# A change to a kernel

A Trainium2 kernel in raw Bass. Each change is traced through the code before it is run; then its result is given, and at the end why.

## The inputs

From the reference program:

~~~python
kernel_name = 'mk_prb_d1_jaxref_r4_1e84d6'
_drawn_inputs = setup_inputs
def setup_inputs(seed: int=0):
    np.random.seed(seed)
    _w = jnp.asarray
    def _L0_attn_setup():
        import jax, jax.numpy as jnp
        import numpy as np
        N_HEADS = 16
        HEAD_DIM = 64
        ROPE_THETA = 10000.0
        EPS = 1e-06
        def _rmsnorm(x, w):
            rms = jnp.sqrt(jnp.mean(jnp.square(x), axis=-1, keepdims=True) + EPS)
            return x / rms * w
        def _rope(x, cos, sin):
            x1, x2 = jnp.split(x, 2, axis=-1)
            return jnp.concatenate([x1 * cos - x2 * sin, x1 * sin + x2 * cos], axis=-1)
        key = jax.random.key(seed)
        ks = jax.random.split(key, 3)
        B, T, C = (2, 512, 256)
        x = jax.random.normal(ks[0], (B, T, C), dtype=jnp.float32)
        wqkv = jax.random.normal(ks[1], (3 * N_HEADS * HEAD_DIM, C), dtype=jnp.float32) * C ** (-0.5)
        wo = jax.random.normal(ks[2], (C, N_HEADS * HEAD_DIM), dtype=jnp.float32) * (N_HEADS * HEAD_DIM) ** (-0.5)
        q_norm_w = jnp.ones((HEAD_DIM,), dtype=jnp.float32)
        k_norm_w = jnp.ones((HEAD_DIM,), dtype=jnp.float32)
        return {'x': x, 'wqkv': wqkv, 'wo': wo, 'q_norm_w': q_norm_w, 'k_norm_w': k_norm_w}
    _L0_attn_in = _L0_attn_setup()
    def _L0_ffn_setup():
        import jax, jax.numpy as jnp
        import numpy as np
        B, S, H, E = (2, 2048, 256, 8)
        SCALE = 0.5
        key = jax.random.key(seed)
        k1, k2 = jax.random.split(key)
        x = jax.random.normal(k1, (B, S, H), dtype=jnp.float32)
        gate_w = jax.random.normal(k2, (E, H), dtype=jnp.float32) * 0.02
        coeff = SCALE * (1.0 + 0.05 * jnp.arange(E, dtype=jnp.float32))
        expert_w = coeff[:, None, None] * jnp.eye(H, dtype=jnp.float32)
        return {'x': x, 'gate_w': gate_w, 'expert_w': expert_w}
    _L0_ffn_in = _L0_ffn_setup()
    _d = {'L0_attn_x': _L0_attn_in['x'], 'L0_attn_wqkv': _L0_attn_in['wqkv'], 'L0_attn_wo': _L0_attn_in['wo'], 'L0_attn_q_norm_w': _L0_attn_in['q_norm_w'], 'L0_attn_k_norm_w': _L0_attn_in['k_norm_w'], 'L0_ffn_gate_w': _L0_ffn_in['gate_w'], 'L0_ffn_expert_w': _L0_ffn_in['expert_w']}
    _x0 = _d['L0_attn_x']
    _d['L0_attn_x'] = jax.random.normal(jax.random.fold_in(jax.random.key(seed), 1), (16, 512, 256), dtype=_x0.dtype)
    del _x0
    return _d
def setup_inputs(seed=0):
    import zlib
    import numpy as np
    out = dict(_drawn_inputs(seed))
    spreads = {'L0_attn_q_norm_w': (1.0, 0.6), 'L0_attn_k_norm_w': (1.0, 0.6)}
    factors = {}
    for name, (base, spread) in spreads.items():
        noise = np.random.default_rng([zlib.crc32(name.encode()), seed]).standard_normal(out[name].shape)
        drawn = base * np.exp(spread * noise) if base else spread * noise
        out[name] = jnp.asarray(drawn.astype(out[name].dtype))
    for name, factor in factors.items():
        out[name] = (out[name] * factor).astype(out[name].dtype)
    return out
~~~

## The kernel

This version passes the check below.

~~~python
from contextlib import ExitStack
import numpy as np
import concourse.bass as bass
from concourse import mybir
from concourse.alu_op_type import AluOpType as ALU
ACT = mybir.ActivationFunctionType
AX = mybir.AxisListType
F32 = mybir.dt.float32
F32R = mybir.dt.float32r
BF16 = mybir.dt.bfloat16
U32 = mybir.dt.uint32
P = 128
HEADS = 16
D = 64
HEADS_OF_PAIR = 2
PAIRS = HEADS // HEADS_OF_PAIR
SCALE = D ** -0.5
RMS_EPS = 1e-6
LN_EPS = 1e-5
MASKED = -1e30
TERMS = ((0, 0), (0, 1), (1, 0))
class Banks:
    def __init__(self, qkv, qt=None, kt=None, ot=None, proj=None, exp=None, xt=None):
        self.qkv, self.qt, self.kt, self.ot = qkv, qt, kt, ot
        self.proj, self.exp, self.xt = proj, exp, xt
PAIR_BANKS = Banks(qkv=(2, 1, 0, 1), ot=2, exp=(0, 2, 1, 0), qt=2, kt=0)
LAST_PAIR_BANKS = Banks(exp=(2, 1, 0, 1), ot=2, xt=(0, 2), qkv=(0, 2, 0, 2), proj=(0, 1), qt=2, kt=0)
OWN_OT = Banks(qkv=None, ot=2)
QKV_STEPS = {0: 0, 1: 1, 2: 2, 3: 3}
EXPERT_STEPS = {4: 0, 5: 1, 8: 2}
LAST_EXPERT_STEPS = {0: 0, 1: 1, 2: 2, 3: 3}
XT_STEP = 4
QK_STEP = 8
CHOOSE_STEP = 2
PROJECT_STEP = 5
LAST_QKV_STEPS = {5: 0, 6: 1, 7: 2, 8: 3}
STATS_STEPS = {0: (0, 1), 1: (2, 3)}
NORM_STEP = 2
OT_STEP = 2
ITEMS = [(h, i) for i in (1, 3, 2, 0) for h in range(2)]
STEPS = len(ITEMS) + 2
BY_ACT = (0, 2, 3, 4, 6)
class Seen:
    def __init__(self, eng):
        self.eng, self.n = eng, {}
    def __call__(self, sem, by=1):
        self.n[sem] = self.n.get(sem, 0) + by
        return self.n[sem]
    def settle(self):
        for sem, n in self.n.items():
            self.eng.sem_inc(sem, -n)
        self.n = {}
def block_program(nc, x, wqkv_t, wo_t, norm_w, rope_cos, rope_sin, expert_t, out):
    B, T, C = x.shape
    NT = T // P
    NC = C // P
    E = expert_t.shape[2]
    NI = HEADS_OF_PAIR * NT
    PW = 2 * D
    assert PW == P and E == PAIRS and C == 2 * P and T == 512
    x_rows = x.rearrange("b (t p) c -> b p t c", p=P)
    out_rows = out.rearrange("b (t p) c -> b p t c", p=P)
    with ExitStack() as ctx:
        def sb(name, shape, dt=F32):
            return ctx.enter_context(nc.sbuf_tensor(name, shape, dt))
        def sem(name):
            return ctx.enter_context(nc.semaphore(name))
        w_qkv = sb("w_qkv", [P, 2, NC, E + PAIRS * 3 * PW], F32R)
        w_exp = sb("w_exp", [P, 2, NC, E, C], F32R)
        w_out = sb("w_out", [P, 2, PAIRS, C], F32R)
        t_cos = sb("t_cos", [P, NT, 2, D])
        t_sin = sb("t_sin", [P, NT, 2, D])
        nw = sb("nw", [P, 2, D])
        ident = sb("ident", [P, P])
        ident_b = sb("ident_b", [P, P], BF16)
        mask_b = sb("mask_b", [P, P], BF16)
        expert_no = sb("expert_no", [P, E])
        expert_no_i = sb("expert_no_i", [P, E], mybir.dt.int32)
        neg_half = sb("neg_half", [P, NT])
        xin = sb("xin", [P, NT, C])
        xn = sb("xn", [P, NT, C])
        out_sb = xn
        res = sb("res", [P, NT, C])
        acc = sb("acc", [P, NT, C])
        xn_t = sb("xn_t", [P, 2, NC, T], F32R)
        o_t = sb("o_t", [P, 2, PAIRS, T], F32R)
        ln_stat = sb("ln_stat", [P, NT, 6])
        ln_mv = sb("ln_mv", [P, NT, 2])
        ln_ve = sb("ln_ve", [P, NT])
        ln_rstd = sb("ln_rstd", [P, NT])
        top = sb("top", [P, NT, 8])
        top_i = sb("top_i", [P, NT, 8], U32)
        chosen = sb("chosen", [P, NT])
        onehot = sb("onehot", [P, NT, E])
        scores_g = sb("scores_g", [P, NT, E])
        work = sb("work", [P, 4, NT * 2 * PW])
        qk = work[:, 0, :].rearrange("p (t n) -> p t n", t=NT)
        qk_cos = work[:, 1, :].rearrange("p (t n) -> p t n", t=NT)
        qk_sin = work[:, 2, :].rearrange("p (t n) -> p t n", t=NT)
        qk_rot = work[:, 3, :].rearrange("p (t n) -> p t n", t=NT)
        qk_sq = sb("qk_sq", [P, 2, 4, D + 1])
        v = sb("v", [P, 2, NT, PW])
        ss = sb("ss", [P, NT, 4])
        rms_inv = sb("rms_inv", [P, NT, 4])
        q_scale = sb("q_scale", [P, NT, 2])
        q_t = sb("q_t", [P, 2, T], F32R)
        k_t = sb("k_t", [P, 2, T], F32R)
        prob = sb("prob", [P, 2, T])
        prob_t = sb("prob_t", [P, 2, T])
        neg_max = sb("neg_max", [P, NT, 2])
        bias = sb("bias", [P, NT, 2])
        row_sum = sb("row_sum", [P, NT, 2])
        row_inv = sb("row_inv", [P, NT, 2])
        o_rows = sb("o_rows", [P, NT, PW])
        ps_g = [ctx.enter_context(nc.psum_tensor(f"ps_g{i}", [P, 512], F32)) for i in range(3)]
        ps_s = [ctx.enter_context(nc.psum_tensor(f"ps_s{i}", [P, 512], F32)) for i in range(2)]
        ps_p = [ctx.enter_context(nc.psum_tensor(f"ps_p{i}", [P, 512], F32)) for i in range(2)]
        ps_o = ctx.enter_context(nc.psum_tensor("ps_o", [P, 512], F32))
        s_consts_dve = sem("s_consts_dve")
        s_iota_dve = sem("s_iota_dve")
        s_pool_self = sem("s_pool_self")
        s_masks_pe = sem("s_masks_pe")
        s_weights_pe = sem("s_weights_pe")
        w_loaded = [sem(f"w_loaded{i}") for i in range(2)]
        s_w_free = sem("s_w_free")
        s_x_loaded = sem("s_x_loaded")
        s_x_free = sem("s_x_free")
        s_var_pool = sem("s_var_pool")
        s_rstd_dve = sem("s_rstd_dve")
        s_xn_pe = sem("s_xn_pe")
        s_xn_pool = sem("s_xn_pool")
        s_res_dve = sem("s_res_dve")
        s_xt_act = sem("s_xt_act")
        s_xt_hi_dve = sem("s_xt_hi_dve")
        s_gate_dve = sem("s_gate_dve")
        s_qkv_act = sem("s_qkv_act")
        s_qk_dve = sem("s_qk_dve")
        s_sq_free = sem("s_sq_free")
        s_products_pool = sem("s_products_pool")
        s_ss_pool = sem("s_ss_pool")
        s_rot_pe = sem("s_rot_pe")
        s_qk_t_act = sem("s_qk_t_act")
        s_qk_hi_dve = sem("s_qk_hi_dve")
        s_scores_dve = sem("s_scores_dve")
        s_bias_act = sem("s_bias_act")
        s_prob_pe = sem("s_prob_pe")
        s_pt_act = sem("s_pt_act")
        s_pt_dve = sem("s_pt_dve")
        s_prob_t_act = sem("s_prob_t_act")
        s_prob_t_dve = sem("s_prob_t_dve")
        s_expert_dve = sem("s_expert_dve")
        s_o_dve = sem("s_o_dve")
        s_o_pe = sem("s_o_pe")
        s_ot_act = sem("s_ot_act")
        s_ot_hi_dve = sem("s_ot_hi_dve")
        s_proj_dve = sem("s_proj_dve")
        s_dve_self = sem("s_dve_self")
        s_out_ready = sem("s_out_ready")
        s_out_stored = sem("s_out_stored")
        s_out_last = sem("s_out_last")
        g_free = [sem(f"g_free{i}") for i in range(3)]
        block = ctx.enter_context(nc.Block())
        def batches(eng, batch):
            with eng.Fori(0, B - 1) as b:
                batch(b, False)
            batch(B - 1, True)
        def pairs(eng, pair, seen):
            pair(0, "first", PAIRS - 1, 1, 0)
            seen.settle()
            with eng.Fori(0, PAIRS // 2 - 1) as n:
                pair(n * 2 + 1, "inner", n * 2, n * 2 + 2, 1)
                pair(n * 2 + 2, "inner", n * 2 + 1, n * 2 + 3, 0)
                seen.settle()
            pair(PAIRS - 1, "last", PAIRS - 2, 0, 1)
            seen.settle()
        def gate_cols(hp):
            return E if isinstance(hp, int) and hp == 0 else 0
        def plan(kind, last):
            if kind != "last":
                return PAIR_BANKS, EXPERT_STEPS, QKV_STEPS
            return LAST_PAIR_BANKS, LAST_EXPERT_STEPS, {} if last else LAST_QKV_STEPS
        chunk = 2 * P * NT * 2
        staged = work[:, :, :].rearrange("p a n -> p (a n)")
        def weight_chunks():
            cols = PAIRS * 3 * PW // 2
            for c in range(NC):
                for at, n in ((0, E + cols), (E + cols, cols)):
                    yield w_qkv[:, :, c, at:at + n], wqkv_t[:, c, at:at + n]
            for c in range(NC):
                yield (w_exp[:, :, c, :, :].rearrange("p a e n -> p a (e n)"),
                       expert_t[:, c, :, :].rearrange("p e n -> p (e n)"))
            yield (w_out[:, :, :, :].rearrange("p a h n -> p a (h n)"), wo_t.rearrange("p h n -> p (h n)"))
        @block.sync
        def _(sp):
            seen = Seen(sp)
            for dst, src in ((xin[:, :, :], x_rows[0]), (nw[:, :, :], norm_w), (t_cos[:, :, 0, :], rope_cos),
                             (t_sin[:, :, 0, :], rope_sin)):
                sp.dma_start(dst, src).then_inc(s_consts_dve, 16)
            for n, (dst, src) in enumerate(weight_chunks()):
                if n >= 2:
                    sp.wait_ge(s_w_free, seen(s_w_free))
                at = (n % 2) * chunk
                sp.dma_start(staged[:, at:at + src.free_size()], src).then_inc(w_loaded[n % 2], 16)
            sp.sem_inc(s_out_stored, 16)
            seen.settle()
            def batch(b, last):
                if not last:
                    sp.wait_ge(s_x_free, seen(s_x_free))
                    sp.dma_start(xin[:, :, :], x_rows[b + 1]).then_inc(s_x_loaded, 16)
                sp.wait_ge(s_out_ready, seen(s_out_ready))
                sp.dma_start(out_rows[b], out_sb[:, :, :]).then_inc(s_out_last if last else s_out_stored, 16)
                seen.settle()
            batches(sp, batch)
            sp.wait_ge(s_out_last, 16)
        @block.gpsimd
        def _(pool):
            seen = Seen(pool)
            pool.memset(ident[:, :], 0.0)
            pool.memset(ident_b[:, :], 0.0)
            pool.memset(mask_b[:, :], 0.0)
            pool.memset(neg_half[:, :], -0.5)
            pool.memset(qk_sq[:, :, :, D:D + 1], D * RMS_EPS)
            pool.iota(expert_no_i[:, :], [[1, E]], base=0, channel_multiplier=0).then_inc(s_pool_self, 1)
            pool.wait_ge(s_pool_self, seen(s_pool_self))
            for m in (ident, ident_b):
                pool.affine_select(out=m[:, :], in_=m[:, :], compare_op=ALU.not_equal, fill=1.0,
                                   base=0, pattern=[[-1, P]], channel_multiplier=1)
            pool.affine_select(out=mask_b[:, :], in_=mask_b[:, :], compare_op=ALU.is_ge, fill=MASKED,
                               base=0, pattern=[[-1, P]], channel_multiplier=1).then_inc(s_masks_pe, 1)
            pool.tensor_copy(expert_no[:, :], expert_no_i[:, :]).then_inc(s_iota_dve, 1)
            def layernorm():
                pool.wait_ge(s_var_pool, seen(s_var_pool))
                pool.tensor_tensor(ln_rstd[:, :], ln_ve[:, :], neg_half[:, :], ALU.pow).then_inc(s_rstd_dve, 1)
                pool.wait_ge(s_xn_pool, seen(s_xn_pool))
                pool.tensor_tensor(res[:, :, :], xin[:, :, :], xn[:, :, :], ALU.add).then_inc(s_res_dve, 1)
            def rotate_next():
                for t in range(NT):
                    cos, sin, rot = [y[:, t, :].rearrange("p (h two d) -> p h two d", two=2, d=D // 2)
                                     for y in (qk_cos, qk_sin, qk_rot)]
                    pool.wait_ge(s_products_pool, seen(s_products_pool))
                    for a in range(2):
                        pool.tensor_tensor(rot[:, :, a, :], cos[:, :, a, :], sin[:, :, 1 - a, :], ALU.add)
                    pool.wait_ge(s_ss_pool, seen(s_ss_pool))
                    pool.tensor_tensor(rms_inv[:, t, :], ss[:, t, :], neg_half[:, :], ALU.pow)\
                        .then_inc(s_pool_self, 1)
                    pool.wait_ge(s_pool_self, seen(s_pool_self))
                    k_rot = qk_rot[:, t, PW:].rearrange("p (h d) -> p h d", d=D)
                    r = pool.tensor_tensor(k_rot, k_rot, rms_inv[:, t, 2:4].unsqueeze(2).to_broadcast([P, 2, D]), ALU.mult)
                r.then_inc(s_rot_pe, 1)
            layernorm()
            rotate_next()
            seen.settle()
            def batch(b, last):
                def pair(hp, kind, hp_prev, hp_next, slot):
                    if kind == "last" and last:
                        return
                    if kind == "last":
                        layernorm()
                    rotate_next()
                pairs(pool, pair, seen)
            batches(pool, batch)
        @block.scalar
        def _(act):
            seen = Seen(act)
            def take_xt(g):
                for c in range(NC):
                    act.wait_ge(s_xt_act, seen(s_xt_act))
                    act.activation(xn_t[:, 0, c, :], ps_g[g.xt[c]][:, :], ACT.Copy).then_inc(s_xt_hi_dve, 1)
            def take_qkv(t, hp, slot, g):
                gate = gate_cols(hp)
                ps = ps_g[g.qkv[t]][:, gate:]
                act.wait_ge(s_qkv_act, seen(s_qkv_act))
                act.activation(qk[:, t, :], ps[:, 0:2 * PW], ACT.Copy).then_inc(s_qk_dve, 1)
                if t >= 2:
                    act.wait_ge(s_sq_free, seen(s_sq_free))
                act.activation(qk_sq[:, t % 2, :, 0:D], ps[:, 0:2 * PW].rearrange("p (n d) -> p n d", d=D), ACT.Square).then_inc(s_qk_dve, 1)
                if gate:
                    act.activation(scores_g[:, t, :], ps_g[g.qkv[t]][:, 0:E], ACT.Copy).then_inc(s_gate_dve, 1)
                act.activation(v[:, slot, t, :], ps[:, 2 * PW:3 * PW], ACT.Copy).then_inc(g_free[g.qkv[t]], 1)
            def take_qk(g):
                for dst, i in ((k_t, g.kt), (q_t, g.qt)):
                    act.wait_ge(s_qk_t_act, seen(s_qk_t_act))
                    act.activation(dst[:, 0, :], ps_g[i][:, :], ACT.Copy).then_inc(s_qk_hi_dve, 1)
            def take_ot(hp, g):
                act.wait_ge(s_ot_act, seen(s_ot_act))
                act.activation(o_t[:, 0, hp, :], ps_g[g.ot][:, :], ACT.Copy).then_inc(s_ot_hi_dve, 1)
            def softmax(m):
                h, i = ITEMS[m]
                w = (i + 1) * P
                act.wait_ge(s_bias_act, seen(s_bias_act))
                act.activation(prob[:, m % 2, 0:w], ps_s[m % 2][:, 0:w], ACT.Exp, bias=bias[:, i, h:h + 1],
                               scale=q_scale[:, i, h:h + 1], accum_out=row_sum[:, i, h:h + 1]).then_inc(s_prob_pe, 1)
            def take_pt(m):
                w = (ITEMS[m][1] + 1) * P
                act.wait_ge(s_pt_act, seen(s_pt_act))
                act.activation(prob_t[:, m % 2, 0:w], ps_p[m % 2][:, 0:w], ACT.Copy).then_inc(s_prob_t_act, 1)
            take_xt(LAST_PAIR_BANKS)
            for t in range(NT):
                take_qkv(t, 0, 0, LAST_PAIR_BANKS)
            take_qk(LAST_PAIR_BANKS)
            seen.settle()
            def batch(b, last):
                def pair(hp, kind, hp_prev, hp_next, slot):
                    g, _, qkv_steps = plan(kind, last)
                    softmax(0)
                    softmax(1)
                    for step in range(STEPS):
                        if step - 1 in BY_ACT:
                            take_pt(step - 1)
                        if step % 2 == 0 and 0 < step < NI:
                            softmax(step)
                            softmax(step + 1)
                        if kind == "last" and not last and step == XT_STEP:
                            take_xt(g)
                        if step in qkv_steps:
                            take_qkv(qkv_steps[step], hp_next, 1 - slot, g)
                        if kind != "first" and step == OT_STEP:
                            take_ot(hp_prev, g)
                        if kind != "last" and step == QK_STEP:
                            take_qk(g)
                    if kind == "last":
                        take_ot(hp, OWN_OT)
                        if not last:
                            take_qk(g)
                pairs(act, pair, seen)
            batches(act, batch)
        @block.tensor
        def _(pe):
            seen = Seen(pe)
            known_free = set()
            def bank(i):
                if i in known_free:
                    known_free.remove(i)
                else:
                    pe.wait_ge(g_free[i], seen(g_free[i]))
                return ps_g[i]
            def know_free(i):
                pe.wait_ge(g_free[i], seen(g_free[i]))
                known_free.add(i)
            def product(ps, lhs, rhs, parts=range(NC), last_part=NC - 1):
                for c in parts:
                    for a, b in TERMS:
                        r = pe.matmul(ps, lhs(a, c), rhs(b, c), start=(c == 0 and (a, b) == TERMS[0]),
                                      stop=(c == last_part and (a, b) == TERMS[-1]))
                return r
            def tile(t):
                return slice(t * P, (t + 1) * P)
            def transpose_xn(g):
                pe.wait_ge(s_xn_pe, seen(s_xn_pe))
                for c in range(NC):
                    ps = bank(g.xt[c])
                    for t in range(NT):
                        r = pe.transpose(ps[:, tile(t)], xn[:, t, tile(c)], ident[:, :])
                    r.then_inc(s_xt_act, 1)
            def qkv(t, hp, g):
                gate = gate_cols(hp)
                product(bank(g.qkv[t])[:, 0:gate + 3 * PW], lambda a, c: xn_t[:, a, c, tile(t)],
                        lambda b, c: w_qkv[:, b, c, bass.ds(hp * (3 * PW) + (E - gate), gate + 3 * PW)])\
                    .then_inc(s_qkv_act, 1)
            def expert(t, hp, g):
                product(bank(g.exp[t])[:, 0:C], lambda a, c: xn_t[:, a, c, tile(t)],
                        lambda b, c: w_exp[:, b, c, hp, :]).then_inc(s_expert_dve, 1)
            def transpose_o(g):
                pe.wait_ge(s_o_pe, seen(s_o_pe))
                ps = bank(g.ot)
                for t in range(NT):
                    r = pe.transpose(ps[:, tile(t)], o_rows[:, t, :], ident[:, :])
                r.then_inc(s_ot_act, 1)
            def project(t, ps, parts):
                return product(ps[:, (t % 2) * C:(t % 2 + 1) * C], lambda a, c: o_t[:, a, c, tile(t)],
                               lambda b, c: w_out[:, b, c, :], parts, PAIRS - 1)
            def output(g, last):
                ps = bank(g.proj[0])
                project(0, ps, range(0, PAIRS // 2))
                transpose_o(OWN_OT)
                project(0, ps, range(PAIRS // 2, PAIRS - 1))
                know_free(OWN_OT.ot)
                project(0, ps, range(PAIRS - 1, PAIRS))
                project(1, ps, range(PAIRS)).then_inc(s_proj_dve, 1)
                ps = ps_g[g.proj[1]]
                project(2, ps, range(PAIRS - 1, PAIRS))
                project(3, ps, range(0, PAIRS // 2))
                if not last:
                    transpose_qk(g)
                project(3, ps, range(PAIRS // 2, PAIRS)).then_inc(s_proj_dve, 1)
            def transpose_qk(g):
                pe.wait_ge(s_rot_pe, seen(s_rot_pe))
                for n, i in ((1, g.kt), (0, g.qt)):
                    ps = bank(i)
                    for t in range(NT):
                        r = pe.transpose(ps[:, tile(t)], qk_rot[:, t, tile(n)], ident[:, :])
                    r.then_inc(s_qk_t_act, 1)
            def scores(m):
                i = ITEMS[m][1]
                w = (i + 1) * P
                for n, (a, b) in enumerate(TERMS):
                    for h in range(HEADS_OF_PAIR):
                        rows = slice(h * D, (h + 1) * D)
                        pe.matmul(ps_s[h][:, 0:w], q_t[rows, a, tile(i)], k_t[rows, b, 0:w],
                                  start=(n == 0), stop=(n == 2))
                for h in range(HEADS_OF_PAIR):
                    pe.matmul(ps_s[h][:, tile(i)], ident_b[:, :], mask_b[:, :], start=False, stop=True,
                              skip_group_check=True).then_inc(s_scores_dve, 1)
            def transpose_probs(m):
                pe.wait_ge(s_prob_pe, seen(s_prob_pe))
                for j in range(ITEMS[m][1] + 1):
                    r = pe.transpose(ps_p[m % 2][:, tile(j)], prob[:, m % 2, tile(j)], ident[:, :])
                r.then_inc(s_pt_act if m in BY_ACT else s_pt_dve, 1)
            def values(m, slot):
                h, i = ITEMS[m]
                ready = s_prob_t_act if m in BY_ACT else s_prob_t_dve
                pe.wait_ge(ready, seen(ready))
                at = i * PW + h * D
                for j in range(i + 1):
                    r = pe.matmul(ps_o[:, at:at + D], prob_t[:, m % 2, tile(j)], v[:, slot, j, h * D:(h + 1) * D],
                                  start=(j == 0), stop=(j == i))
                return r
            for i in range(3):
                pe.sem_inc(g_free[i], 1)
            pe.wait_ge(s_masks_pe, seen(s_masks_pe))
            pe.wait_ge(s_weights_pe, seen(s_weights_pe))
            transpose_xn(LAST_PAIR_BANKS)
            for i in LAST_PAIR_BANKS.xt:
                know_free(i)
            for t in range(NT):
                qkv(t, 0, LAST_PAIR_BANKS)
            transpose_qk(LAST_PAIR_BANKS)
            seen.settle()
            def batch(b, last):
                def pair(hp, kind, hp_prev, hp_next, slot):
                    g, expert_steps, qkv_steps = plan(kind, last)
                    known_free.clear()
                    know_free(g.qt)
                    if kind == "first":
                        know_free(g.kt)
                    scores(0)
                    for step in range(STEPS):
                        if kind != "last" and step == QK_STEP:
                            transpose_qk(g)
                        if 1 <= step <= NI:
                            transpose_probs(step - 1)
                        if step % 2 == 0 and 0 < step < NI:
                            scores(step)
                        if step in expert_steps:
                            expert(expert_steps[step], hp, g)
                        if kind == "last" and step == PROJECT_STEP:
                            project(2, bank(g.proj[1]), range(PAIRS - 1))
                        if kind == "last" and not last and step == XT_STEP + 1:
                            for i in g.xt:
                                know_free(i)
                        if step in qkv_steps:
                            qkv(qkv_steps[step], hp_next, g)
                        if kind != "first" and step == OT_STEP:
                            transpose_o(g)
                        if step >= 2:
                            r = values(step - 2, slot)
                        if kind == "last" and not last and step == XT_STEP:
                            transpose_xn(g)
                    r.then_inc(s_o_dve, 1)
                    if kind == "last":
                        output(g, last)
                    else:
                        expert(NT - 1, hp, g)
                pairs(pe, pair, seen)
            batches(pe, batch)
        @block.vector
        def _(dve):
            seen = Seen(dve)
            def own(r):
                r.then_inc(s_dve_self, 1)
                dve.wait_ge(s_dve_self, seen(s_dve_self))
            def row_stats(tiles):
                for t in tiles:
                    r = dve.bn_stats(ln_stat[:, t, :], xin[:, t, :])
                return r
            def variances(r):
                own(r)
                for t in range(NT):
                    r = dve.bn_aggr(ln_mv[:, t, :], ln_stat[:, t, :])
                own(r)
                dve.tensor_scalar(ln_ve[:, :], ln_mv[:, :, 1], LN_EPS, None, ALU.add).then_inc(s_var_pool, 1)
            def normalise_x():
                dve.wait_ge(s_rstd_dve, seen(s_rstd_dve))
                for t in range(NT):
                    r = dve.tensor_scalar(xn[:, t, :], xin[:, t, :], ln_mv[:, t, 0:1], ln_rstd[:, t:t + 1],
                                          ALU.subtract, ALU.mult)
                r.then_inc(s_xn_pe, 1)
                dve.drain().then_inc(s_xn_pool, 1)
            def take_xt(g):
                for c in range(NC):
                    dve.wait_ge(s_xt_hi_dve, seen(s_xt_hi_dve))
                    dve.tensor_tensor(xn_t[:, 1, c, :], ps_g[g.xt[c]][:, :], xn_t[:, 0, c, :].bitcast(F32), ALU.subtract)\
                        .then_inc(g_free[g.xt[c]], 1)
            def choose():
                dve.wait_ge(s_gate_dve, seen(s_gate_dve, NT))
                for t in range(NT):
                    r = dve.max(top[:, t, :], scores_g[:, t, :])
                own(r)
                for t in range(NT):
                    r = dve.max_index(top_i[:, t, :], top[:, t, :], scores_g[:, t, :])
                own(r)
                own(dve.tensor_copy(chosen[:, :], top_i[:, :, 0]))
                for t in range(NT):
                    r = dve.tensor_scalar(onehot[:, t, :], expert_no[:, :], chosen[:, t:t + 1], None, ALU.is_equal)
                own(r)
            def rope_products(t):
                dve.wait_ge(s_qk_dve, seen(s_qk_dve))
                src = qk[:, t, :].rearrange("p (n h d) -> p n h d", n=2, h=2)
                for dst, table in ((qk_cos, t_cos), (qk_sin, t_sin)):
                    r = dve.tensor_tensor(dst[:, t, :].rearrange("p (n h d) -> p n h d", n=2, h=2), src,
                                          table[:, t, :, :].unsqueeze(2).to_broadcast([P, 2, 2, D]), ALU.mult)
                r.then_inc(s_products_pool, 1)
                dve.wait_ge(s_qk_dve, seen(s_qk_dve))
                r = dve.tensor_reduce(ss[:, t, :], qk_sq[:, t % 2, :, :], AX.X, ALU.add)
                r.then_inc(s_ss_pool, 1)
                if t < 2:
                    dve.drain().then_inc(s_sq_free, 1)
            def take_qk(g):
                for dst, i in ((k_t, g.kt), (q_t, g.qt)):
                    dve.wait_ge(s_qk_hi_dve, seen(s_qk_hi_dve))
                    dve.tensor_tensor(dst[:, 1, :], ps_g[i][:, :], dst[:, 0, :].bitcast(F32), ALU.subtract)\
                        .then_inc(g_free[i], 1)
                dve.tensor_scalar(q_scale[:, :, :], rms_inv[:, :, 0:2], SCALE * D, None, ALU.mult)
            def row_max(m):
                h, i = ITEMS[m]
                dve.wait_ge(s_scores_dve, seen(s_scores_dve))
                own(dve.tensor_reduce(neg_max[:, i, h:h + 1], ps_s[m % 2][:, 0:(i + 1) * P], AX.X, ALU.max, negate=True))
                dve.tensor_tensor(bias[:, i, h:h + 1], neg_max[:, i, h:h + 1], q_scale[:, i, h:h + 1], ALU.mult)\
                    .then_inc(s_bias_act, 1)
            def take_pt(m):
                w = (ITEMS[m][1] + 1) * P
                dve.wait_ge(s_pt_dve, seen(s_pt_dve))
                dve.tensor_copy(prob_t[:, m % 2, 0:w], ps_p[m % 2][:, 0:w]).then_inc(s_prob_t_dve, 1)
            def take_ot(hp, g):
                dve.wait_ge(s_ot_hi_dve, seen(s_ot_hi_dve))
                dve.tensor_tensor(o_t[:, 1, hp, :], ps_g[g.ot][:, :], o_t[:, 0, hp, :].bitcast(F32), ALU.subtract)\
                    .then_inc(g_free[g.ot], 1)
            def take_expert(t, hp, first, g):
                dve.wait_ge(s_expert_dve, seen(s_expert_dve))
                dve.scalar_tensor_tensor(acc[:, t, :], ps_g[g.exp[t]][:, 0:C], onehot[:, t, bass.ds(hp, 1)],
                                         res[:, t, :] if first else acc[:, t, :], ALU.mult, ALU.add)\
                    .then_inc(g_free[g.exp[t]], 1)
            def invert_sums():
                dve.wait_ge(s_o_dve, seen(s_o_dve))
                own(dve.reciprocal(row_inv[:, :, :], row_sum[:, :, :]))
            def normalise():
                dve.tensor_tensor(o_rows[:, :, :].rearrange("p t (h d) -> p (t h) d", d=D),
                                  ps_o[:, :].rearrange("p (n d) -> p n d", d=D),
                                  row_inv[:, :, :].rearrange("p t h -> p (t h)").unsqueeze(2).to_broadcast([P, NI, D]),
                                  ALU.mult).then_inc(s_o_pe, 1)
            def output(last, g):
                if last:
                    dve.wait_ge(s_out_stored, seen(s_out_stored, 16))
                else:
                    dve.wait_ge(s_res_dve, seen(s_res_dve))
                for half in range(2):
                    dve.wait_ge(s_proj_dve, seen(s_proj_dve))
                    rows = slice(2 * half, 2 * half + 2)
                    dve.tensor_tensor(out_sb[:, rows, :], ps_g[g.proj[half]][:, :].rearrange("p (t c) -> p t c", c=C),
                                      acc[:, rows, :], ALU.add).then_inc(g_free[g.proj[half]], 1)
                    if half == 0 and not last:
                        take_qk(g)
                dve.drain().then_inc(s_out_ready, 1)
                if not last:
                    dve.drain().then_inc(s_x_free, 1)
            dve.wait_ge(s_consts_dve, seen(s_consts_dve, 64))
            variances(row_stats(range(NT)))
            normalise_x()
            for table in (t_cos, t_sin):
                own(dve.tensor_copy(table[:, :, 1, :], table[:, :, 0, :]))
                for t in range(NT):
                    dve.tensor_tensor(table[:, t, :, :], table[:, t, :, :], nw[:, :, :], ALU.mult)
            for n, (dst, src) in enumerate(weight_chunks()):
                dve.wait_ge(w_loaded[n % 2], seen(w_loaded[n % 2], 16))
                w = staged[:, (n % 2) * chunk:(n % 2) * chunk + src.free_size()]
                own(dve.tensor_copy(dst[:, 0, :], w))
                dve.tensor_tensor(dst[:, 1, :], w, dst[:, 0, :].bitcast(F32), ALU.subtract).then_inc(s_w_free, 1)
            dve.drain().then_inc(s_weights_pe, 1)
            take_xt(LAST_PAIR_BANKS)
            for t in range(NT):
                rope_products(t)
            take_qk(LAST_PAIR_BANKS)
            dve.wait_ge(s_iota_dve, seen(s_iota_dve))
            dve.wait_ge(s_res_dve, seen(s_res_dve))
            dve.drain().then_inc(s_x_free, 1)
            row_max(0)
            row_max(1)
            seen.settle()
            def batch(b, last):
                def pair(hp, kind, hp_prev, hp_next, slot):
                    g, expert_steps, qkv_steps = plan(kind, last)
                    if kind == "last" and not last:
                        dve.wait_ge(s_x_loaded, seen(s_x_loaded, 16))
                    for step in range(STEPS):
                        m = step - 1
                        if 0 <= m < NI and m not in BY_ACT:
                            take_pt(m)
                        if step % 2 == 0 and 0 < step < NI:
                            row_max(step)
                            row_max(step + 1)
                        if kind != "last" and step == QK_STEP:
                            take_qk(g)
                        if step - 1 in qkv_steps and step < STEPS - 1:
                            rope_products(qkv_steps[step - 1])
                        if step in expert_steps:
                            take_expert(expert_steps[step], hp, kind == "first", g)
                        if kind == "last" and not last:
                            if step in STATS_STEPS:
                                r = row_stats(STATS_STEPS[step])
                            if step == max(STATS_STEPS):
                                variances(r)
                            if step == NORM_STEP:
                                dve.wait_ge(s_out_stored, seen(s_out_stored, 16))
                                normalise_x()
                            if step == XT_STEP:
                                take_xt(g)
                        if kind != "first" and step == OT_STEP:
                            take_ot(hp_prev, g)
                        if kind == "first" and step == CHOOSE_STEP:
                            choose()
                    if kind == "last":
                        invert_sums()
                        normalise()
                        if not last:
                            rope_products(NT - 1)
                        take_ot(hp, OWN_OT)
                        output(last, g)
                        if not last:
                            row_max(0)
                            row_max(1)
                    else:
                        invert_sums()
                        row_max(0)
                        row_max(1)
                        normalise()
                        take_expert(NT - 1, hp, kind == "first", g)
                pairs(dve, pair, seen)
            batches(dve, batch)
def rope_tables(T, half):
    f = np.float32
    expo = (np.arange(0, 2 * half, 2, dtype=f) / f(2 * half)).astype(np.float64)
    inv = (1.0 / (10000.0 ** expo).astype(f).astype(np.float64)).astype(f)
    ang = (np.arange(T, dtype=f)[:, None] * inv).astype(np.float64)
    return np.cos(ang).astype(f), np.sin(ang).astype(f)
def kernel(**inputs):
    import concourse.bacc as bacc
    from concourse.bass_utils import run_bass_kernel_spmd
    x = np.ascontiguousarray(inputs["L0_attn_x"])
    B, T, C = x.shape
    nt, ncp = T // P, C // P
    wqkv = np.asarray(inputs["L0_attn_wqkv"])
    wqkv_t = wqkv.reshape(3, PAIRS, 2 * D, ncp, P).transpose(4, 3, 1, 0, 2).reshape(P, ncp, PAIRS * 6 * D)
    wo_t = np.asarray(inputs["L0_attn_wo"]).reshape(C, PAIRS, 2 * D).transpose(2, 1, 0)
    gate_w = np.asarray(inputs["L0_ffn_gate_w"])
    gate_t = gate_w.reshape(-1, ncp, P).transpose(2, 1, 0)
    wqkv_t = np.concatenate([gate_t, wqkv_t], axis=2)
    expert_t = np.asarray(inputs["L0_ffn_expert_w"]).reshape(-1, C, ncp, P).transpose(3, 2, 0, 1)
    norm_w = np.stack([np.asarray(inputs["L0_attn_q_norm_w"]), np.asarray(inputs["L0_attn_k_norm_w"])])
    norm_w = np.broadcast_to(norm_w, (P, 2, D))
    cos, sin = rope_tables(T, D // 2)
    rope_cos = np.concatenate([cos, cos], 1).reshape(nt, P, D).transpose(1, 0, 2)
    rope_sin = np.concatenate([sin, -sin], 1).reshape(nt, P, D).transpose(1, 0, 2)
    arrays = {
        "x": x, "wqkv_t": wqkv_t, "wo_t": wo_t, "norm_w": norm_w, "rope_cos": rope_cos, "rope_sin": rope_sin,
        "expert_t": expert_t,
    }
    arrays = {f"in_{k}": np.ascontiguousarray(a) for k, a in arrays.items()}
    nc = bacc.Bacc("TRN2", target_bir_lowering=False, num_devices=1)
    args = [nc.dram_tensor(k, a.shape, mybir.dt.from_np(a.dtype), kind="ExternalInput").ap() for k, a in arrays.items()]
    args.append(nc.dram_tensor("out", x.shape, F32, kind="ExternalOutput").ap())
    block_program(nc, *args)
    r = run_bass_kernel_spmd(nc, [arrays], core_ids=[0])
    return r.results[0]["out"]
~~~

## The check

Each version is built for the chip and then run in the instruction-level simulator with its race detector on. The run must end, and the outputs must be finite and agree with the reference within bounds. A version can fail by a data race, a semaphore race, a deadlock, NaN or inf, wrong values, a read of memory that it has not written, or a refusal by the build. The simulator fills memory that was never written with NaN and refuses most reads of bytes that still belong to an earlier tile. The race detector takes semaphore waits and drains, with what follows from them, as order. Queue order serves between TensorE's matmuls and transposes, except in the row-tile case below; on another engine it does not order a compute instruction's write after an earlier compute instruction's read, whatever the distance. It also counts as data races, when nothing orders them, two engines on one PSUM bank and 32-partition quadrant, reads included; two matmuls from different row tiles of one tiling mode into one bank and quadrant; and two Pool instructions in which different Q7 cores both read or both write the same 16 partitions, the cores being counted from each operand's start partition. A wait on an engine's compute instruction covers its earlier compute instructions. Most reads of SBUF or PSUM bytes last written under another tensor's name are refused, padding included.

## Change 1, to the kernel above

~~~diff
--- before.py
+++ after.py
@@ -20,12 +20,11 @@
 MASKED = -1e30
 TERMS = ((0, 0), (0, 1), (1, 0))
 class Banks:
-    def __init__(self, qkv, qt=None, kt=None, ot=None, proj=None, exp=None, xt=None):
-        self.qkv, self.qt, self.kt, self.ot = qkv, qt, kt, ot
+    def __init__(self, qkv, qt=None, kt=None, proj=None, exp=None, xt=None):
+        self.qkv, self.qt, self.kt = qkv, qt, kt
         self.proj, self.exp, self.xt = proj, exp, xt
-PAIR_BANKS = Banks(qkv=(2, 1, 0, 1), ot=2, exp=(0, 2, 1, 0), qt=2, kt=0)
-LAST_PAIR_BANKS = Banks(exp=(2, 1, 0, 1), ot=2, xt=(0, 2), qkv=(0, 2, 0, 2), proj=(0, 1), qt=2, kt=0)
-OWN_OT = Banks(qkv=None, ot=2)
+PAIR_BANKS = Banks(qkv=(2, 1, 0, 1), exp=(0, 2, 1, 0), qt=2, kt=0)
+LAST_PAIR_BANKS = Banks(exp=(2, 1, 0, 1), xt=(0, 2), qkv=(0, 2, 0, 2), proj=(0, 1), qt=2, kt=0)
 QKV_STEPS = {0: 0, 1: 1, 2: 2, 3: 3}
 EXPERT_STEPS = {4: 0, 5: 1, 8: 2}
 LAST_EXPERT_STEPS = {0: 0, 1: 1, 2: 2, 3: 3}
@@ -111,7 +110,6 @@
         bias = sb("bias", [P, NT, 2])
         row_sum = sb("row_sum", [P, NT, 2])
         row_inv = sb("row_inv", [P, NT, 2])
-        o_rows = sb("o_rows", [P, NT, PW])
         ps_g = [ctx.enter_context(nc.psum_tensor(f"ps_g{i}", [P, 512], F32)) for i in range(3)]
         ps_s = [ctx.enter_context(nc.psum_tensor(f"ps_s{i}", [P, 512], F32)) for i in range(2)]
         ps_p = [ctx.enter_context(nc.psum_tensor(f"ps_p{i}", [P, 512], F32)) for i in range(2)]
@@ -149,7 +147,8 @@
         s_prob_t_act = sem("s_prob_t_act")
         s_prob_t_dve = sem("s_prob_t_dve")
         s_expert_dve = sem("s_expert_dve")
-        s_o_dve = sem("s_o_dve")
+        s_sum_dve = sem("s_sum_dve")
+        s_inv_pool = sem("s_inv_pool")
         s_o_pe = sem("s_o_pe")
         s_ot_act = sem("s_ot_act")
         s_ot_hi_dve = sem("s_ot_hi_dve")
@@ -233,8 +232,15 @@
                 pool.tensor_tensor(ln_rstd[:, :], ln_ve[:, :], neg_half[:, :], ALU.pow).then_inc(s_rstd_dve, 1)
                 pool.wait_ge(s_xn_pool, seen(s_xn_pool))
                 pool.tensor_tensor(res[:, :, :], xin[:, :, :], xn[:, :, :], ALU.add).then_inc(s_res_dve, 1)
-            def rotate_next():
-                for t in range(NT):
+            def scale_probs(m):
+                h, i = ITEMS[m]
+                w = (i + 1) * P
+                if h == 0:
+                    pool.wait_ge(s_inv_pool, seen(s_inv_pool))
+                pool.tensor_scalar(prob[:, h, 0:w], prob[:, h, 0:w], row_inv[:, i, h:h + 1], None, ALU.mult)\
+                    .then_inc(s_prob_pe, 1)
+            def rotate_next(tiles=range(NT)):
+                for t in tiles:
                     cos, sin, rot = [y[:, t, :].rearrange("p (h two d) -> p h two d", two=2, d=D // 2)
                                      for y in (qk_cos, qk_sin, qk_rot)]
                     pool.wait_ge(s_products_pool, seen(s_products_pool))
@@ -246,17 +252,27 @@
                     pool.wait_ge(s_pool_self, seen(s_pool_self))
                     k_rot = qk_rot[:, t, PW:].rearrange("p (h d) -> p h d", d=D)
                     r = pool.tensor_tensor(k_rot, k_rot, rms_inv[:, t, 2:4].unsqueeze(2).to_broadcast([P, 2, D]), ALU.mult)
-                r.then_inc(s_rot_pe, 1)
+                if tiles[-1] == NT - 1:
+                    r.then_inc(s_rot_pe, 1)
             layernorm()
             rotate_next()
             seen.settle()
             def batch(b, last):
                 def pair(hp, kind, hp_prev, hp_next, slot):
-                    if kind == "last" and last:
-                        return
-                    if kind == "last":
+                    for m in (0, 1):
+                        scale_probs(m)
+                    if kind == "last" and not last:
                         layernorm()
-                    rotate_next()
+                    if kind != "last":
+                        rotate_next(range(0, 2))
+                    for m in (2, 3):
+                        scale_probs(m)
+                    if kind != "last":
+                        rotate_next(range(2, 4))
+                    for m in range(4, NI):
+                        scale_probs(m)
+                    if kind == "last" and not last:
+                        rotate_next()
                 pairs(pool, pair, seen)
             batches(pool, batch)
         @block.scalar
@@ -281,15 +297,15 @@
                 for dst, i in ((k_t, g.kt), (q_t, g.qt)):
                     act.wait_ge(s_qk_t_act, seen(s_qk_t_act))
                     act.activation(dst[:, 0, :], ps_g[i][:, :], ACT.Copy).then_inc(s_qk_hi_dve, 1)
-            def take_ot(hp, g):
+            def take_ot(hp):
                 act.wait_ge(s_ot_act, seen(s_ot_act))
-                act.activation(o_t[:, 0, hp, :], ps_g[g.ot][:, :], ACT.Copy).then_inc(s_ot_hi_dve, 1)
+                act.activation(o_t[:, 0, hp, :], ps_o[:, :], ACT.Copy).then_inc(s_ot_hi_dve, 1)
             def softmax(m):
                 h, i = ITEMS[m]
                 w = (i + 1) * P
                 act.wait_ge(s_bias_act, seen(s_bias_act))
                 act.activation(prob[:, m % 2, 0:w], ps_s[m % 2][:, 0:w], ACT.Exp, bias=bias[:, i, h:h + 1],
-                               scale=q_scale[:, i, h:h + 1], accum_out=row_sum[:, i, h:h + 1]).then_inc(s_prob_pe, 1)
+                               scale=q_scale[:, i, h:h + 1], accum_out=row_sum[:, i, h:h + 1]).then_inc(s_sum_dve, 1)
             def take_pt(m):
                 w = (ITEMS[m][1] + 1) * P
                 act.wait_ge(s_pt_act, seen(s_pt_act))
@@ -315,11 +331,11 @@
                         if step in qkv_steps:
                             take_qkv(qkv_steps[step], hp_next, 1 - slot, g)
                         if kind != "first" and step == OT_STEP:
-                            take_ot(hp_prev, g)
+                            take_ot(hp_prev)
                         if kind != "last" and step == QK_STEP:
                             take_qk(g)
                     if kind == "last":
-                        take_ot(hp, OWN_OT)
+                        take_ot(hp)
                         if not last:
                             take_qk(g)
                 pairs(act, pair, seen)
@@ -360,21 +376,14 @@
             def expert(t, hp, g):
                 product(bank(g.exp[t])[:, 0:C], lambda a, c: xn_t[:, a, c, tile(t)],
                         lambda b, c: w_exp[:, b, c, hp, :]).then_inc(s_expert_dve, 1)
-            def transpose_o(g):
-                pe.wait_ge(s_o_pe, seen(s_o_pe))
-                ps = bank(g.ot)
-                for t in range(NT):
-                    r = pe.transpose(ps[:, tile(t)], o_rows[:, t, :], ident[:, :])
-                r.then_inc(s_ot_act, 1)
             def project(t, ps, parts):
                 return product(ps[:, (t % 2) * C:(t % 2 + 1) * C], lambda a, c: o_t[:, a, c, tile(t)],
                                lambda b, c: w_out[:, b, c, :], parts, PAIRS - 1)
             def output(g, last):
                 ps = bank(g.proj[0])
                 project(0, ps, range(0, PAIRS // 2))
-                transpose_o(OWN_OT)
                 project(0, ps, range(PAIRS // 2, PAIRS - 1))
-                know_free(OWN_OT.ot)
+                pe.wait_ge(s_o_pe, seen(s_o_pe))
                 project(0, ps, range(PAIRS - 1, PAIRS))
                 project(1, ps, range(PAIRS)).then_inc(s_proj_dve, 1)
                 ps = ps_g[g.proj[1]]
@@ -407,13 +416,15 @@
                     r = pe.transpose(ps_p[m % 2][:, tile(j)], prob[:, m % 2, tile(j)], ident[:, :])
                 r.then_inc(s_pt_act if m in BY_ACT else s_pt_dve, 1)
             def values(m, slot):
-                h, i = ITEMS[m]
-                ready = s_prob_t_act if m in BY_ACT else s_prob_t_dve
-                pe.wait_ge(ready, seen(ready))
-                at = i * PW + h * D
+                i = ITEMS[m][1]
+                for n in (m, m + 1):
+                    ready = s_prob_t_act if n in BY_ACT else s_prob_t_dve
+                    pe.wait_ge(ready, seen(ready))
                 for j in range(i + 1):
-                    r = pe.matmul(ps_o[:, at:at + D], prob_t[:, m % 2, tile(j)], v[:, slot, j, h * D:(h + 1) * D],
-                                  start=(j == 0), stop=(j == i))
+                    for h in range(HEADS_OF_PAIR):
+                        rows = slice(h * D, (h + 1) * D)
+                        r = pe.matmul(ps_o[rows, tile(i)], v[:, slot, j, rows], prob_t[:, h, tile(j)],
+                                      start=(j == 0), stop=(j == i))
                 return r
             for i in range(3):
                 pe.sem_inc(g_free[i], 1)
@@ -437,6 +448,10 @@
                     for step in range(STEPS):
                         if kind != "last" and step == QK_STEP:
                             transpose_qk(g)
+                        if step >= 3 and step % 2 == 1:
+                            if kind != "first" and step == 3:
+                                pe.wait_ge(s_o_pe, seen(s_o_pe))
+                            r = values(step - 3, slot)
                         if 1 <= step <= NI:
                             transpose_probs(step - 1)
                         if step % 2 == 0 and 0 < step < NI:
@@ -450,13 +465,9 @@
                                 know_free(i)
                         if step in qkv_steps:
                             qkv(qkv_steps[step], hp_next, g)
-                        if kind != "first" and step == OT_STEP:
-                            transpose_o(g)
-                        if step >= 2:
-                            r = values(step - 2, slot)
                         if kind == "last" and not last and step == XT_STEP:
                             transpose_xn(g)
-                    r.then_inc(s_o_dve, 1)
+                    r.then_inc(s_ot_act, 1)
                     if kind == "last":
                         output(g, last)
                     else:
@@ -531,23 +542,19 @@
                 w = (ITEMS[m][1] + 1) * P
                 dve.wait_ge(s_pt_dve, seen(s_pt_dve))
                 dve.tensor_copy(prob_t[:, m % 2, 0:w], ps_p[m % 2][:, 0:w]).then_inc(s_prob_t_dve, 1)
-            def take_ot(hp, g):
+            def take_ot(hp):
                 dve.wait_ge(s_ot_hi_dve, seen(s_ot_hi_dve))
-                dve.tensor_tensor(o_t[:, 1, hp, :], ps_g[g.ot][:, :], o_t[:, 0, hp, :].bitcast(F32), ALU.subtract)\
-                    .then_inc(g_free[g.ot], 1)
+                dve.tensor_tensor(o_t[:, 1, hp, :], ps_o[:, :], o_t[:, 0, hp, :].bitcast(F32), ALU.subtract)\
+                    .then_inc(s_o_pe, 1)
             def take_expert(t, hp, first, g):
                 dve.wait_ge(s_expert_dve, seen(s_expert_dve))
                 dve.scalar_tensor_tensor(acc[:, t, :], ps_g[g.exp[t]][:, 0:C], onehot[:, t, bass.ds(hp, 1)],
                                          res[:, t, :] if first else acc[:, t, :], ALU.mult, ALU.add)\
                     .then_inc(g_free[g.exp[t]], 1)
-            def invert_sums():
-                dve.wait_ge(s_o_dve, seen(s_o_dve))
-                own(dve.reciprocal(row_inv[:, :, :], row_sum[:, :, :]))
-            def normalise():
-                dve.tensor_tensor(o_rows[:, :, :].rearrange("p t (h d) -> p (t h) d", d=D),
-                                  ps_o[:, :].rearrange("p (n d) -> p n d", d=D),
-                                  row_inv[:, :, :].rearrange("p t h -> p (t h)").unsqueeze(2).to_broadcast([P, NI, D]),
-                                  ALU.mult).then_inc(s_o_pe, 1)
+            def invert_sums(m):
+                i = ITEMS[m][1]
+                dve.wait_ge(s_sum_dve, seen(s_sum_dve, 2))
+                dve.reciprocal(row_inv[:, i, :], row_sum[:, i, :]).then_inc(s_inv_pool, 1)
             def output(last, g):
                 if last:
                     dve.wait_ge(s_out_stored, seen(s_out_stored, 16))
@@ -615,24 +622,22 @@
                             if step == XT_STEP:
                                 take_xt(g)
                         if kind != "first" and step == OT_STEP:
-                            take_ot(hp_prev, g)
+                            take_ot(hp_prev)
                         if kind == "first" and step == CHOOSE_STEP:
                             choose()
+                        if step % 2 == 0 and step < NI:
+                            invert_sums(step)
                     if kind == "last":
-                        invert_sums()
-                        normalise()
                         if not last:
                             rope_products(NT - 1)
-                        take_ot(hp, OWN_OT)
+                        take_ot(hp)
                         output(last, g)
                         if not last:
                             row_max(0)
                             row_max(1)
                     else:
-                        invert_sums()
                         row_max(0)
                         row_max(1)
-                        normalise()
                         take_expert(NT - 1, hp, kind == "first", g)
                 pairs(dve, pair, seen)
             batches(dve, batch)
~~~

### Trace

1. The diff, hunk by hunk.
   - `Banks` loses `ot`; `OWN_OT` goes, so bank 2 of `ps_g` has no O-transpose user.
   - `o_rows` goes; `s_o_dve` is replaced by `s_sum_dve` and `s_inv_pool`.
   - Pool gains `scale_probs`, in place on `prob[:, h, 0:w]`; `rotate_next` is split into tiles.
   - ACT: `take_ot` reads `ps_o`; `softmax` signals `s_sum_dve`.
   - PE: `transpose_o` goes; `values` writes O transposed into `ps_o[rows, tile(i)]`, `v` stationary, `prob_t` moving, both heads per call at odd steps; `s_ot_act` comes from the last `values`.
   - DVE: `take_ot` reads `ps_o` and signals `s_o_pe`; `invert_sums(m)` runs per item pair at even steps.

2. Operands. `pool.tensor_scalar` reads and writes SBUF with a [P,1] fp32 scalar, legal for Pool. In `values`, lhsT is `v[:, slot, j, rows]` [128, 64], rhs is `prob_t[:, h, tile(j)]` [128, 128], and the output is 64 partitions at 0 or 64 by 128 columns. Contraction is over s: out[d, q] = sum v[s,d] prob_t[s,q]. `prob_t` of item m holds, in block j, prob transposed, [s, q]. Correct. `prob_t` slot m%2 equals h, since ITEMS alternates h. The output layout [pair dims, T] is the one `o_t` held after the old transpose.

3. `start` flags in one bank. Heads use partitions 0-63 and 64-127, distinct quadrants, so interleaved groups do not clear one another. Within a quadrant, groups for i run one after another on disjoint columns; each completes before the next start clears bits, not data. Both are column tiles at row 0 with K=128, so no row-tile conflict arises.

4. `values` timing. At step 3, `values(0)` needs prob_t items 0 and 1. ACT's `take_pt(0)` is at step 1; `take_pt(1)` is DVE (1 not in BY_ACT) at step 2. PE `transpose_probs(0)` and `(1)` occur at steps 1 and 2. At step 3, `values(0)` now precedes `transpose_probs(2)`. Steps 5, 7, 9 take items 2, 4, 6; STEPS is 10, so step 9 is last, and `transpose_probs(7)` is at step 8. All four are covered.

5. Does anything overwrite `prob_t` slot 0 early? `take_pt(2)` waits `s_pt_act` from `transpose_probs(2)`, which PE issues after `values(0)` at step 3. That increment covers earlier PE instructions. `take_pt(3)` is ACT too, by slot 1, later still. Item 5 (DVE) waits `s_pt_dve` from transpose 5, after `values(2)` at step 5. Item 0 of the next pair: its transpose follows `values(6)`. Closed.

6. `prob`: softmax(2) overwrites slot 0 after `transpose_probs(0)` and Pool's in-place scale read it. In ACT, at step 2, `take_pt(1)` is not ACT's. Order in ACT: step 1 take_pt(0), then step 2 softmax(2), softmax(3). softmax(2) waits `s_bias_act` from `row_max(2)`, which waits `s_scores_dve` of `scores(2)`, issued by PE at step 2 after `transpose_probs(1)`. The scores increment covers transposes 0 and 1, which waited on Pool's `s_prob_pe`. Closed. `s_prob_pe` now has only Pool increments, one per item, and PE waits per item.

7. Row inverses. DVE `invert_sums(0)` is at the end of step 0, waiting `s_sum_dve` by 2; softmax 0 and 1 of the pair follow biases made earlier. `row_max(2)` is at step 2 and `invert_sums(2)` at the end of step 2; likewise 4 and 6. Does an ACT `accum_out` increment cover the accumulator write? The same instruction completes it. `row_inv[:, i, :]` is rewritten one pair later; Pool's earlier read preceded `s_prob_pe`, then PE transposes, then later scores, then DVE `row_max`. `row_sum` rewriting by the next pair's softmax follows DVE `row_max`'s bias increments, which cover the reciprocal. Closed.

8. Is there a deadlock through Pool? Pool order in an inner pair: scale 0,1; rotate tiles 0,1; scale 2,3; rotate 2,3; scale 4..7. Tile t=0 needs `rope_products(0)` at DVE step 1, tile 1 at step 2, tile 2 at step 3, tile 3 at step 4. At DVE step 2: `take_pt(1)`, `row_max(2)`, `row_max(3)`, `rope_products(1)`, `take_expert` none, `take_ot(hp_prev)`, `invert_sums(2)`. `take_pt(1)` needs transpose 1, hence scale 1, which comes before rotation. `rope_products(0)` at step 1 needs ACT `take_qkv(0)`, ACT step 0, after softmax 1. PE qkv(0) at step 0 uses bank 2.

9. At steps 3 and 4: `take_pt(3)` is ACT; DVE `row_max(4)` at step 4 needs `scores(4)`, PE step 4 after `transpose_probs(3)`, after Pool scale 3, after Pool rotates 0,1, from DVE steps 1 and 2. ACT at step 2 does softmax(2), softmax(3), take_qkv(2); the square for t=2 waits `s_sq_free`, from DVE step 1. Pool rotates 2,3 need DVE `rope_products(3)`, at step 4 after `row_max(5)`. `row_max(4)` does not need scale 4. Scale 4 then needs `invert_sums(4)`, end of step 4, after `take_expert(0)` at step 4. PE step 4 issues scores(4), then expert(0), before transpose 4 at step 5. No cycle.

10. `take_ot(hp_prev)` at step 2. ACT waits `s_ot_act`, incremented by the previous pair's last `values`, before PE leaves that pair. PE waits `s_o_pe` at step 3 before overwriting `ps_o`. DVE reaches `take_ot` at step 2 after `take_pt(1)` and row_max(2), row_max(3), which need nothing of PE past its step 2. ACT step 2: softmax 2, 3, `take_qkv(2)`, then take_ot; `qkv(2)` at PE step 2 uses bank 0, freed by `take_qkv`/`take_expert`.

11. Free counts for banks must be rerun with `ot` gone. Inner: `know_free(2)` consumes `take_qk`'s free of bank 2 (q); the k free on bank 0 is consumed by `bank(i)` of `expert(3)`. Bank 2 users: qkv0 (known), then expert 1 at step 5, then transpose_qk(q). Each waits once. Bank 0: qkv2 at step 2, expert 0 at step 4, transpose_qk k at step 8, expert 3 at the end. PE transposes k at step 8 before `expert(2)` on bank 1. `expert(3)` waits g_free[0] from `take_qk`. The next pair's bank 0 first use waits for `take_expert(3)`. In "first", `know_free(kt)` likewise consumes the initial k free.

12. Last, not final batch: bank 0 has expert 2 at step 2, `xt[0]` at step 4, qkv(0) at 5, qkv(2) at 7, `proj[0]` and the k transpose in `output`; bank 2 has expert 0 at step 0 (known), xt[1] at step 4, qkv(1) at 6, qkv(3) at 8, q transpose in `output`. At step 5 `know_free` takes 0 and 2; qkv0 uses 0, qkv1 uses 2, qkv2 waits 0, qkv3 waits 2. `output`: `bank(0)` waits qkv2's free; transpose_qk k waits bank 0's proj free, and q waits bank 2's qkv3 free, formerly taken by `transpose_o`. Bank 1: experts 1 and 3, then proj[1]. Counts agree. In the final batch only expert 0 touches bank 2; leftovers do not matter.

13. Could `output`'s `take_qk` on ACT come before `take_ot`? ACT does take_ot, then take_qk; DVE does `rope_products(3)`, take_ot, then output. PE waits `s_o_pe` before the final project parts; Pool's last rotation needs `rope_products(3)`, issued earlier. The last pair's Pool `layernorm` sits between scale 1 and scale 2. It waits `s_var_pool` at DVE step 1 and `s_xn_pool` from step 2's `normalise_x`. That DVE step first needs row_max(2,3), from scale 0 and 1 only; `invert_sums(2)` follows `normalise_x`. No cycle. `normalise_x` waits `s_out_stored`, an external store already issued.

14. In the last pair, `rotate_next()` comes after scale 7, while `rope_products(0)` and later run at DVE steps 6 to 9. Does any DVE wait there require rotation? The square's reuse uses `s_sq_free`, from DVE. No. But `project(2)` at step 5 reads `o_t` 0..6: pair 6's low half is taken at DVE step 2, and PE waited `s_o_pe` at step 3. Closed.

15. Scale-0 dependency across pairs: `rms_inv` q entries are rewritten by Pool tile 0 in the pair while `q_scale` was read by DVE `take_qk` earlier. Pool waits `s_ss_pool` after DVE work, covering it. `qk_rot` rewriting after PE's transposes follows scale and PE chains. Rewriting `q_scale` at DVE step 8 against ACT softmax 6,7: `s_qk_hi_dve` comes after softmax on ACT. Closed.

16. Race on `ps_o`: ACT copy, then DVE subtract after `s_ot_hi_dve`, then PE after `s_o_pe`. For the next batch's first pair, PE's wait was met in `output`. `v` slot rewrite by take_qkv at step 0 into slot 1-slot: `values` of the previous pair there must finish. ACT's qkv wait comes from PE's later matmul, covering it. Pool core conflicts: all new operands start at partition 0.

17. Forecast: no fault survives. The riskiest new access is Pool's in-place scale of `prob` against softmax's rewrite, closed by `pe.wait_ge(s_prob_pe, ...)` followed by `s_scores_dve` and `s_bias_act`. A pass is expected, with residual doubt about the interleaved schedule.

Verdict before the run: it passes the check (chance of passing: 80 in 100).

### Result

The version passed the check. It also gave the right result on a Trainium2 chip.

## Why change 1 passed

A near version failed with a data race:

~~~text
RaceCondition: Single-core race (core 0)
WRITE(prob_t) without proper synchronization with prior op READ(prob_t) which is PE instruction #89, but this WRITE is only synchronized with PE instructions through #82.
Prior Instruction I-1125 :  PE Matmult wait:S[s_prob_t_dve]>=1 out=[dt.float32@ps_o_set+128:[[512, 64], [1, 128]]] in=[dt.float32@prob_t_set:[[1024, 128], [1, 128]], dt.float32@v_set:[[1024, 128], [1, 64]]] start_tensor_calc=True stop_tensor_calc=False tile_size=(128, 64) tile_position=(0, 0) 
[cut]
~~~

From that version to this one:

~~~diff
--- before.py
+++ after.py
@@ -21,10 +21,9 @@
 TERMS = ((0, 0), (0, 1), (1, 0))
 class Banks:
-    def __init__(self, qkv, qt=None, kt=None, ot=None, proj=None, exp=None, xt=None):
-        self.qkv, self.qt, self.kt, self.ot = qkv, qt, kt, ot
+    def __init__(self, qkv, qt=None, kt=None, proj=None, exp=None, xt=None):
+        self.qkv, self.qt, self.kt = qkv, qt, kt
         self.proj, self.exp, self.xt = proj, exp, xt
-PAIR_BANKS = Banks(qkv=(2, 1, 0, 1), ot=2, exp=(0, 2, 1, 0), qt=2, kt=0)
-LAST_PAIR_BANKS = Banks(exp=(2, 1, 0, 1), ot=2, xt=(0, 2), qkv=(0, 2, 0, 2), proj=(0, 1), qt=2, kt=0)
-OWN_OT = Banks(qkv=None, ot=2)
+PAIR_BANKS = Banks(qkv=(2, 1, 0, 1), exp=(0, 2, 1, 0), qt=2, kt=0)
+LAST_PAIR_BANKS = Banks(exp=(2, 1, 0, 1), xt=(0, 2), qkv=(0, 2, 0, 2), proj=(0, 1), qt=2, kt=0)
 QKV_STEPS = {0: 0, 1: 1, 2: 2, 3: 3}
 EXPERT_STEPS = {4: 0, 5: 1, 8: 2}
@@ -261,8 +260,8 @@
             def batch(b, last):
                 def pair(hp, kind, hp_prev, hp_next, slot):
+                    for m in (0, 1):
+                        scale_probs(m)
                     if kind == "last" and not last:
                         layernorm()
-                    for m in (0, 1):
-                        scale_probs(m)
                     if kind != "last":
                         rotate_next(range(0, 2))
@@ -450,4 +449,8 @@
                         if kind != "last" and step == QK_STEP:
                             transpose_qk(g)
+                        if step >= 3 and step % 2 == 1:
+                            if kind != "first" and step == 3:
+                                pe.wait_ge(s_o_pe, seen(s_o_pe))
+                            r = values(step - 3, slot)
                         if 1 <= step <= NI:
                             transpose_probs(step - 1)
@@ -463,8 +466,4 @@
                         if step in qkv_steps:
                             qkv(qkv_steps[step], hp_next, g)
-                        if step >= 3 and step % 2 == 1:
-                            if kind != "first" and step == 3:
-                                pe.wait_ge(s_o_pe, seen(s_o_pe))
-                            r = values(step - 3, slot)
                         if kind == "last" and not last and step == XT_STEP:
                             transpose_xn(g)
~~~

The place most easily broken is the reuse of `prob_t`. Its slot is `m % 2`, and one `values` call now reads both slots, so item 2 may not be copied into slot 0 until `values(0)` has read item 0.

ACT's `take_pt(2)` waits only on `s_pt_act`, raised by the last transpose of `transpose_probs(2)`. This version issues `r = values(step - 3, slot)` ahead of `transpose_probs(step - 1)` in step 3. By the check's stated rule a wait on an engine's compute instruction covers its earlier compute instructions, so that increment covers the reads.

In the near version `values` stood after the transposes and after `qkv`, so the increment came before the reads. The message fits. The matmul blamed writes `ps_o` at +128, which is `tile(1)`, and reads `prob_t` at offset 0: `values(0)`, j = 0, h = 0. Between the last transpose of item 2 and it stand the six matmuls of `qkv(3)` (two chunks, three terms), so #82 plus 7 gives #89. The writing instruction is cut off; it is likely `take_pt(2)`.

Before the change, `values(step - 2, slot)` was issued a step ahead of the transpose whose copy reuses its slot.

The trace in hindsight. The forecast was right. Step 5 decided it: `values(0)` precedes the transpose whose increment releases `take_pt(2)`; the near run shows that very race in the other order.

Step 13, "an external store already issued": false for batch 0, where `sp.sem_inc(s_out_stored, 16)` supplies the 16. Step 14, "run at DVE steps 6 to 9": false; tiles 0 to 2 run at steps 6, 7 and 8, and `step < STEPS - 1` puts `rope_products(NT - 1)` after the loop. Step 15, "q_scale was read by DVE take_qk": false; it writes `q_scale` and reads `rms_inv`.

Step 17 ranks the Pool scale above `prob_t`, a judgement. The pass settles its "residual doubt" for the simulator, the chip run for the output.

To carry over. When a consumer is regrouped to read several buffer slots at once, find the increment that releases each slot's next writer and check that the consumer's reads are issued before the instruction carrying it.
